# A change to a kernel

A Trainium2 kernel in raw Bass. Each change is traced through the code before it is run; then its result is given, and at the end why.

## The inputs

The reference program's inputs, by name, type and shape:

~~~text
x: float32 [32, 64, 256]
ctx_2048: float32 [32, 64, 256]
mask_1xSxS2_ff0: float32 [1, 64, 64]
L0_attn_Wq: float32 [256, 256]
L0_attn_Wk: float32 [256, 128]
L0_attn_Wv: float32 [256, 128]
L0_attn_Wo: float32 [256, 256]
L0_attn_lam_q1: float32 [8]
L0_attn_lam_k1: float32 [8]
L0_attn_lam_q2: float32 [8]
L0_attn_lam_k2: float32 [8]
L0_attn_g: float32 [16]
L0_xattn_W: float32 [64, 64]
L0_ffn_select_weight: float32 [8, 256, 8]
L0_ffn_select_mean_diff: float32 [8, 256]
L0_ffn_imp_center: float32 [8]
L0_ffn_imp_slope: float32 [8]
L0_ffn_lora_update: float32 [8, 256, 8]
L0_ffn_lora_degen: float32 [8, 256, 8]
L0_ffn_bias_w: float32 [8, 256]
L0_ffn_debias_w: float32 [8, 256]
L1_attn_A_log: float32 [32]
L1_attn_D: float32 [32]
L1_attn_B_w: float32 [64, 256]
L1_attn_B_b: float32 [64]
L1_attn_C_w: float32 [64, 256]
L1_attn_C_b: float32 [64]
L1_attn_dt_w: float32 [32, 256]
L1_attn_dt_b: float32 [32]
L1_attn_out_w: float32 [256, 256]
L1_attn_out_b: float32 [256]
L1_xattn_Wq: float32 [256, 2048]
L1_xattn_bq: float32 [2048]
L1_xattn_Wk: float32 [256, 512]
L1_xattn_bk: float32 [512]
L1_xattn_Wv: float32 [256, 512]
L1_xattn_bv: float32 [512]
L1_xattn_Wo: float32 [2048, 256]
L1_xattn_qn_w: float32 [128]
L1_xattn_kn_w: float32 [128]
L1_ffn_Wg: float32 [8, 256, 256]
L1_ffn_Wu: float32 [8, 256, 256]
L1_ffn_Wd: float32 [8, 256, 256]
L1_ffn_Ga: float32 [2, 256, 64]
L1_ffn_Gb: float32 [2, 64, 256]
L1_ffn_Ua: float32 [2, 256, 64]
L1_ffn_Ub: float32 [2, 64, 256]
L1_ffn_Da: float32 [2, 256, 64]
L1_ffn_Db: float32 [2, 64, 256]
L1_ffn_Wr: float32 [256, 8]
L1_ffn_temperature: float32 [1]
~~~

## The kernel

This version passes the check below. Parts that the changes do not touch are left out, as marked.

~~~python
import math
from contextlib import ExitStack
import numpy as np
import concourse.bass as bass
from concourse import mybir
F32 = mybir.dt.float32
F32R = mybir.dt.float32r
BF16 = mybir.dt.bfloat16
ALU = mybir.AluOpType
ACT = mybir.ActivationFunctionType
AX = mybir.AxisListType
P = 128
BATCH, SEQ, E = 32, 64, 256
TILES = BATCH * SEQ // P
# ... lines 15 to 28 left out
    def sb(self, name, shape, dtype=F32):
        return self.ctx.enter_context(self.nc.sbuf_tensor(name, shape, dtype))
    def sem(self, name):
        self.semaphores.append(self.nc.alloc_semaphore(name=name))
        return self.semaphores[-1]
# ... lines 34 to 44 left out
class RowNorm:
    def __init__(self, core, stage, scope, count=TILES):
        nc = core.nc
        sb = lambda name, shape: scope.enter_context(nc.sbuf_tensor(f"{stage}_{name}", shape, F32))
        self.core, self.count = core, count
        self.sum2, self.half = sb("sum2", [P, count]), sb("half", [P, count])
        self.spread, self.mean = sb("spread", [P, count]), sb("mean", [P, count])
        self.var, self.log_var = sb("var", [P, count]), sb("log_var", [P, count])
        self.rstd = sb("rstd", [P, count])
# ... lines 54 to 58 left out
    def on_vector(self, dve):
# ... lines 60 to 65 left out
        nc.vector.tensor_scalar(self.mean[:], self.sum2[:], 0.5, None, ALU.mult).then_inc(self.moments, 1)
# ... lines 67 to 69 left out
    def on_scalar(self, act):
        nc = self.core.nc
        act.wait_ge(self.var_ready, 1)
        nc.scalar.activation(self.log_var[:], self.var[:], ACT.Ln, bias=self.eps[:]).then_inc(self.log_ready, 1)
        act.wait_ge(self.log_ready, 1)
        nc.scalar.activation(self.rstd[:], self.log_var[:], ACT.Exp, scale=-0.5).then_inc(self.ready, 1)
    def normalise(self, out, t):
        return self.core.nc.vector.tensor_scalar(
            out, self.core.x[:, t, :], self.mean[:, bass.ts(t, 1)], self.rstd[:, bass.ts(t, 1)],
            ALU.subtract, ALU.mult)
# ... lines 80 to 82 left out
        self.core = core
# ... lines 84 to 90 left out
        core, tiles = self.core, self.groups()[g]
# ... lines 92 to 95 left out
        core, tiles = self.core, self.groups()[g]
# ... lines 97 to 100 left out
C_HEADS, C_HD = 8, 8
HALF_HEADS = C_HEADS // 2
PARTS = 3
K_TERMS = (0, 0, 0, 1, 1, 2)
TERMS = len(K_TERMS)
MAX_ROW = TERMS * C_HD
STACK_ROWS = MAX_ROW + PARTS
LANES, LANE = 2, 64
RING = 4
V_COLS = 32
SELU_SCALE, SELU_ALPHA = 1.0507009873554805, 1.6732632423543772
def head_at(place):
    return place % LANES * HALF_HEADS + place // LANES
class FeatureStacks:
    def __init__(self, core, scope):
        sb = lambda name, shape, dt=F32: scope.enter_context(core.nc.sbuf_tensor(f"stacks_{name}", shape, dt))
        self.dram = core.dram
        self.zeros = sb("zeros", [P, E])
        self.parts = sb("parts", [P, RING, PARTS, E], BF16)
        self.q_stack = sb("q_stack", [P, RING, 2, HALF_HEADS, E], BF16)
        self.k_stack = sb("k_stack", [P, RING, 2, HALF_HEADS, E], BF16)
    def store(self, sp, name, tile, term, part):
        to = self.dram[name].rearrange("(a d) g f -> a g d f", d=C_HD)[term, bass.ts(tile, 2 * C_HEADS)]
        return sp.dma_start(to, part)
    def load(self, sp, name, stack, tile, slot, done):
        of = self.dram[name][:, bass.ts(tile, 2 * C_HEADS), :].rearrange("p (b l h) f -> p b l (h f)", b=2, l=LANES)
        for lane in range(LANES):
            sp.dma_start(stack[LANE * lane:LANE * lane + MAX_ROW, slot].rearrange("p b h f -> p b (h f)"), of[:, :, lane]).then_inc(done, 16)
    def load_q(self, sp, tile, slot, done):
        of = self.dram["q_parts"][:, bass.ts(tile, 2 * C_HEADS), :].rearrange("p (b l h) f -> p b l (h f)", b=2, l=LANES)
        for lane in range(LANES):
            first = LANE * lane
            for a in range(PARTS):
                count = (PARTS - a) * C_HD
                sp.dma_start(self.q_stack[first:first + count, slot].rearrange("p b h f -> p b (h f)"), of[0:count, :, lane]).then_inc(done, 16)
                first += count
    def load_k(self, sp, tile, slot, done):
        self.load(sp, "k_parts", self.k_stack, tile, slot, done)
D_HEADS, D_KV_HEADS, D_HD = 16, 8, 8
D_DV = 2 * D_HD
LAMBDA_INIT = 0.8 - 0.6 * math.exp(-0.3 * 12)
RMS_EPS = 1e-6
def differential_attention(core, stacks):
    nc, dram, ps, ident = core.nc, core.dram, core.psum, core.ident
    with ExitStack() as scope:
        sb = lambda name, shape, dt=F32: scope.enter_context(nc.sbuf_tensor(f"da_{name}", shape, dt))
        sem = lambda name: core.sem(f"da_{name}")
        first_rows, ln, lead_ln = FirstRows(core), RowNorm(core, "da", scope), RowNorm(core, "da_lead", scope, RING)
        w_qk = sb("w_qk", [P, KC, 6 * P])
        w_v = sb("w_v", [P, KC, P])
        w_o = sb("w_o", [P, KC, E])
        gain = sb("gain", [P, 1])
        rotary = sb("rotary", [P, 2, 3 * P])
        head_mask = sb("head_mask", [P, D_HEADS // 2])
        causal = sb("causal", [P, 8 * SEQ], BF16)
        causal_rows = sb("causal_rows", [P, P], BF16)
# ... lines 157 to 162 stand in the diff
        kept = sb("kept", [P, TILES, 2, P])
        values = sb("values", [P, 2, D_KV_HEADS, 64])
        top = sb("top", [P, 2, D_HEADS])
        probs = sb("probs", [P, 2, D_HEADS * SEQ])
        probsT = sb("probsT", [P, 2, D_HEADS * SEQ])
        headsT = sb("headsT", [P, 1024])
        inv = sb("inv", [P, 2, D_HEADS])
        part0, part1 = sb("part0", [P, E]), sb("part1", [P, E])
        attn, squares, scaled = sb("attn", [P, E]), sb("squares", [P, E]), sb("scaled", [P, E])
        square_sum, rms_log, rms_inv = sb("square_sum", [P, D_HEADS]), sb("rms_log", [P, D_HEADS]), sb("rms_inv", [P, D_HEADS])
        attnT = sb("attnT", [P, E])
        first_ln = RowNorm(core, "first", scope, RING)
        context = sb("context", [P, TILES, E])
        k_parts, k_rest = sb("k_parts", [P, TILES, PARTS, E], BF16), sb("k_rest", [P, E])
        q_rows, q_rest = sb("q_rows", [P, RING, E]), sb("q_rest", [P, E])
        loaded = sem("loaded")
        consts_set, lam_ready, lam_dots, lam_exps, wo_scaled, lam_steps = (
            sem(n) for n in ("consts_set", "lam_ready", "lam_dots", "lam_exps", "wo_scaled", "lam_steps"))
        xn_ready, xT_psum, xT_ready, v_projected, projected, v_kept, rot_parts, rot_ready, values_ready, keys_ready = (
            sem(n) for n in ("xn_ready", "xT_psum", "xT_ready", "v_projected", "projected", "v_kept", "rot_parts", "rot_ready", "values_ready", "keys_ready"))
        scored, top_raw, top_ready, shifted, exp_done, probsT_psum, probsT_ready = (
            core.sems("da_" + n, 2) for n in ("scored", "top_raw", "top_ready", "shifted", "exp_done", "probsT_psum", "probsT_ready"))
        heads_psum, headsT_ready, heads_rows, inv_ready, parts_ready, attn_ready, squares_ready, square_sums = (
            sem(n) for n in ("heads_psum", "headsT_ready", "heads_rows", "inv_ready", "parts_ready", "attn_ready", "squares_ready", "square_sums"))
        rms_logs, rms_ready, scaled_ready, attnT_psum, attnT_ready, out_psum, x_ready, stats_done = (
            sem(n) for n in ("rms_logs", "rms_ready", "scaled_ready", "attnT_psum", "attnT_ready", "out_psum", "x_ready", "stats_done"))
        context_loaded = core.sems("da_context_loaded", TILES // RING)
        ones_loaded, zeros_set, k_highs, k_step, k_split, k_stored = (
# ... lines 191 to 197 stand in the diff
        def pipeline(eng, turn):
            first, last = 1, TILES - 3
            for t in range(-3, first):
                turn(t, lambda k: 0 <= k < TILES)
            with eng.Fori(first, NORM_TURN) as t:
                turn(t, lambda k: True)
            for t in range(NORM_TURN, NORM_TURN + 4):
                turn(t, lambda k: True)
            with eng.Fori(NORM_TURN + 4, last) as t:
                turn(t, lambda k: True)
            for t in range(last, TILES + 1):
                turn(t, lambda k: 0 <= k < TILES)
        def started(t, first):
            return not isinstance(t, int) or t >= first
        def at(t, turn):
            return isinstance(t, int) and t == turn
        @block.sync
        def _(sp):
            first_rows.load(sp, 0)
            first_rows.load_ident(sp)
            for out, src in ((w_qk[:], chunked(dram["da_w_qk"])), (w_v[:], chunked(dram["da_w_v"]))):
                sp.dma_start(out, src).then_inc(projection_loaded, 16)
            for g in range(1, first_rows.PARTS):
                first_rows.load(sp, g)
            for out, src in ((rotary[:], dram["rotary"]),
                             (head_mask[:], dram["da_head_mask"]), (causal[:], dram["causal"]), (causal_rows[:], dram["causal_rows"]),
                             (lam_in[:], dram["da_lam"]), (w_o[:], chunked(dram["da_w_o"])), (gain[:], dram["da_gain"]),
                             ):
                sp.dma_start(out, src).then_inc(loaded, 16)
            for g in range(0, TILES, RING):
                rows = dram["ctx"].rearrange("(t p) e -> p t e", p=P)[:, g:g + RING, :]
                sp.dma_start(context[:, g:g + RING], rows).then_inc(context_loaded[g // RING], 16)
            for lane in range(LANES):
                sp.dma_start(stacks.k_stack[LANE * lane + MAX_ROW:LANE * lane + STACK_ROWS].rearrange("p r b h f -> p (r b h f)"), dram["fa_ones"]).then_inc(ones_loaded, 16)
            def store_keys(n):
                sp.wait_ge(k_split, n + 1)
                for term, a in enumerate(K_TERMS):
                    stacks.store(sp, "k_parts", n, term, k_parts[:, n, a]).then_inc(k_stored, 16)
            STORED = TILES - RING
            with sp.Fori(0, STORED) as n:
                store_keys(n)
            for n in range(RING):
                sp.wait_ge(q_split, n + 1)
                for a in range(PARTS):
                    stacks.store(sp, "q_parts", n, a, stacks.parts[:, n, a]).then_inc(q_stored, 16)
            sp.wait_ge(k_stored, 16 * TERMS * STORED)
            for n in range(RING):
                sp.wait_ge(q_stored, 16 * PARTS * RING)
                stacks.load_q(sp, n, n, stacked)
                stacks.load_k(sp, n, n, stacked)
            for n in range(STORED, TILES):
                store_keys(n)
            for group in context_loaded:
                sp.wait_ge(group, 16)
            sp.wait_ge(projection_loaded, 32)
            sp.wait_ge(stacked, 16 * (LANES + LANES * PARTS) * RING)
# ... lines 254 to 258 left out
        def _(pool):
# ... lines 260 to 274 left out
            def split_queries(n):
                pool.wait_ge(q_highs, n + 1)
                if n:
                    pool.wait_ge(q_split, n)
                nc.gpsimd.tensor_tensor(q_rest[:], q_rows[:, n], stacks.parts[:, n, 0], ALU.subtract).then_inc(q_step, 1)
                pool.wait_ge(q_step, 2 * n + 1)
                nc.gpsimd.tensor_tensor(stacks.parts[:, n, 1], q_rest[:], stacks.zeros[:], ALU.add).then_inc(q_step, 1)
                pool.wait_ge(q_step, 2 * n + 2)
                nc.gpsimd.tensor_tensor(stacks.parts[:, n, 2], q_rest[:], stacks.parts[:, n, 1], ALU.subtract).then_inc(q_split, 1)
            def turn(t, valid):
                if valid(t):
                    pool.wait_ge(v_kept, t + 1)
                    pool.wait_ge(k_split, t + 1)
                    if started(t, 1):
                        pool.wait_ge(heads_psum, 2 * t)
                    if started(t, -1) and valid(t + 1):
                        pool.wait_ge(keys_ready, t + 2)
                    for half in range(2):
                        rows = slice(64 * half, 64 * half + 64)
                        done = nc.gpsimd.tensor_copy(values[rows, :, :, half * 17:half * 17 + D_DV],
                                                     kept[rows, t].rearrange("p b (h d) -> p b h d", d=D_DV))
                    done.then_inc(values_ready, 1)
                if valid(t + 2):
                    pool.wait_ge(rot_ready, t + 3)
                    if valid(t):
                        pool.wait_ge(values_ready, t + 1)
                    nc.gpsimd.tensor_tensor(
                        keys[:], rot[:, None, 2 * P:3 * P].to_broadcast([P, D_HEADS // 2, P]),
                        head_mask[:, :, None].to_broadcast([P, D_HEADS // 2, P]), ALU.mult).then_inc(keys_ready, 1)
                if valid(t + 1):
                    split_keys(t + 1)
                for k in range(2):
                    if at(t, NORM_TURN + 2 + k):
                        split_queries(2 * k)
                        split_queries(2 * k + 1)
                        pool.wait_ge(q_split, 2 * k + 2)
            pipeline(pool, turn)
        @block.scalar
        def _(act):
            act.preload_act_table_set(EXP_LN)
            lead_ln.on_scalar(act)
            def turn(t, valid):
                if isinstance(t, int) and t == -2:
                    act.wait_ge(lam_dots, 1)
                    nc.scalar.activation(lam_exp[:], lam_dot[:], ACT.Exp).then_inc(lam_exps, 1)
                if valid(t - 1):
                    act.wait_ge(attn_ready, t)
                    nc.scalar.activation(squares[:], attn[:], ACT.Square).then_inc(squares_ready, 1)
                def take_probsT(r):
                    for c in range(2):
                        act.wait_ge(probsT_psum[r], 2 * t + (c + 1))
                        nc.scalar.copy(probsT[:, r, c * 512:(c + 1) * 512], ps[:, 6 + c, :]).then_inc(probsT_ready[r], 1)
                def exponentials(r):
                    act.wait_ge(shifted[r], t + 2)
                    nc.scalar.activation(probs[:, r], probs[:, r], ACT.Exp).then_inc(exp_done[r], 1)
                if at(t, 0):
# ... lines 331 to 336 stand in the diff
                    nc.scalar.activation(rms_log[:], square_sum[:], ACT.Ln, bias=rms_eps[:], scale=1.0 / D_DV).then_inc(rms_logs, 1)
                    act.wait_ge(rms_logs, t)
                    nc.scalar.activation(rms_inv[:], rms_log[:], ACT.Exp, scale=-0.5).then_inc(rms_ready, 1)
                if valid(t + 1):
                    exponentials(0)
                if valid(t):
                    for c in range(2):
                        act.wait_ge(heads_psum, 2 * t + (c + 1))
                        nc.scalar.copy(headsT[:, c * 512:(c + 1) * 512], ps[:, c, :]).then_inc(headsT_ready, 1)
                if valid(t - 1):
                    act.wait_ge(attnT_psum, t)
                    nc.scalar.copy(attnT[:], ps[:, 2, 0:E]).then_inc(attnT_ready, 1)
                if valid(t + 3):
                    act.wait_ge(xT_psum, t + 4)
                    nc.scalar.copy(xT[:], ps[:, 3, 0:E]).then_inc(xT_ready, 1)
                if valid(t + 1):
                    exponentials(1)
                if valid(t + 3):
                    act.wait_ge(v_projected, t + 4)
                    for b in range(2):
                        for half in range(2):
                            done = nc.scalar.copy(kept[64 * half:64 * half + 64, t + 3, b, :], ps[64 * b:64 * b + 64, 3, 2 * P:3 * P])
                    done.then_inc(v_kept, 1)
                if valid(t + 1):
                    if at(t, -1):
                        act.wait_ge(context_loaded[0], 16)
                    if at(t, 0):
                        for group in context_loaded[1:]:
                            act.wait_ge(group, 16)
                    nc.scalar.copy(k_parts[:, t + 1, 0], context[:, t + 1]).then_inc(k_highs, 1)
                if at(t, NORM_TURN):
                    first_ln.on_scalar(act)
                if at(t, NORM_TURN + 1):
                    for n in range(RING):
                        act.wait_ge(q_rows_ready, n + 1)
                        nc.scalar.copy(stacks.parts[:, n, 0], q_rows[:, n]).then_inc(q_highs, 1)
            pipeline(act, turn)
        @block.vector
        def _(dve):
            first_rows.stats(dve, 0)
            lead_ln.on_vector(dve)
            nc.vector.memset(rms_eps[:], RMS_EPS)
            dve.wait_ge(lead_ln.ready, 1)
            dve.sem_inc(x_ready, 1)
            by_head = lambda a: a.rearrange("p (h d) -> p h d", d=D_DV)
            scores = [ps[:, 2 + 2 * r:4 + 2 * r, :].rearrange("p b (h s) -> p (b h) s", s=SEQ) for r in range(2)]
            heads = ps[:, 6:8, :].rearrange("p r (g c) -> p r g c", c=64)
            sums = heads[:, :, :, 0:34].rearrange("p r g (h d) -> p r g h d", d=17)[:, :, :, :, D_DV]
            weighted = [heads[:, r, :, 0:34].rearrange("p g (h d) -> p g h d", d=17)[:, :, :, 0:D_DV] for r in range(2)]
            pair = lambda a: a.rearrange("p (g h) -> p g h", h=2)
            quad = lambda a: a.rearrange("p (g h d) -> p g h d", h=2, d=D_DV)
            spread = lambda a: pair(a)[:, :, :, None].to_broadcast([P, D_HEADS // 2, 2, D_DV])
            def lambda_dots():
                dve.wait_ge(loaded, LOADS)
                nc.vector.tensor_tensor(lam_prod[:], lam_in[:, 0:2], lam_in[:, 2:4], ALU.mult).then_inc(lam_steps, 1)
                dve.wait_ge(lam_steps, 1)
                nc.vector.tensor_reduce(lam_dot[:], lam_prod[:], AX.X, ALU.add).then_inc(lam_dots, 1)
                for c in range(KC):
                    nc.vector.tensor_scalar(w_o[:, c], w_o[:, c], gain[:], 1.0 - LAMBDA_INIT, ALU.mult, ALU.mult).then_inc(wo_scaled, 1)
            def lambda_difference():
                dve.wait_ge(lam_exps, 1)
                nc.vector.tensor_tensor(lam[:], lam_exp[:, 0:1], lam_exp[:, 1:2], ALU.subtract).then_inc(lam_steps, 1)
                dve.wait_ge(lam_steps, 2)
                nc.vector.tensor_scalar(minus_lam[:], lam[:], LAMBDA_INIT, -1.0, ALU.add, ALU.mult).then_inc(lam_ready, 1)
            def turn(t, valid):
                def maxima(r):
                    dve.wait_ge(scored[r], t + 2)
                    nc.vector.tensor_reduce(top[:, r], scores[r], AX.X, ALU.max).then_inc(top_raw[r], 1)
                def bound(r):
                    dve.wait_ge(top_raw[r], t + 2)
                    nc.vector.tensor_scalar(top[:, r], top[:, r], FLT_MAX, -FLT_MAX, ALU.min, ALU.max).then_inc(top_ready[r], 1)
                def shift(r):
                    dve.wait_ge(top_ready[r], t + 2)
                    if started(t, 0):
                        dve.wait_ge(probsT_psum[r], 2 * t + 2)
                    nc.vector.scalar_tensor_tensor(
                        probs[:, r].rearrange("p (h s) -> p h s", s=SEQ), scores[r], FLT_MAX,
                        top[:, r, :, None].to_broadcast([P, D_HEADS, SEQ]), ALU.min, ALU.subtract).then_inc(shifted[r], 1)
                if at(t, NORM_TURN + 1):
                    dve.wait_ge(first_ln.ready, 1)
                    nc.vector.tensor_scalar(first_ln.rstd[:], first_ln.rstd[:], C_HD ** -0.5, None, ALU.mult).then_inc(first_scaled, 1)
# ... lines 418 to 427 stand in the diff
                    dve.wait_ge(projected, t + 3)
                    nc.vector.tensor_tensor(rot_b[:], ps[:, 1, 0:3 * P], rotary[:, 1], ALU.mult)
                    nc.vector.tensor_tensor(rot_a[:], ps[:, 0, 0:3 * P], rotary[:, 0], ALU.mult).then_inc(rot_parts, 1)
                if valid(t + 1):
                    maxima(0)
                    bound(0)
                    shift(0)
                if valid(t - 1):
                    dve.wait_ge(squares_ready, t)
                    nc.vector.tensor_reduce(square_sum[:], by_head(squares[:]), AX.X, ALU.add).then_inc(square_sums, 1)
                if valid(t + 1):
                    maxima(1)
                    bound(1)
                if valid(t + 2):
                    dve.wait_ge(rot_parts, t + 3)
                    nc.vector.tensor_tensor(rot[:], rot_a[:], rot_b[:], ALU.add).then_inc(rot_ready, 1)
                if valid(t - 1):
                    dve.wait_ge(rms_ready, t)
                    nc.vector.tensor_tensor(by_head(scaled[:]), by_head(attn[:]), rms_inv[:, :, None].to_broadcast([P, D_HEADS, D_DV]),
                                            ALU.mult).then_inc(scaled_ready, 1)
                if valid(t + 1):
                    shift(1)
                if valid(t):
                    dve.wait_ge(heads_rows, t + 1)
                    nc.vector.reciprocal(inv[:].rearrange("p r (g h) -> p r g h", h=2), sums).then_inc(inv_ready, 1)
                    dve.wait_ge(inv_ready, t + 1)
                    nc.vector.tensor_tensor(quad(part0[:]), weighted[0], spread(inv[:, 0]), ALU.mult)
                    nc.vector.tensor_tensor(quad(part1[:]), weighted[1], spread(inv[:, 1]), ALU.mult).then_inc(parts_ready, 1)
                    if isinstance(t, int) and t == 0:
                        dve.wait_ge(lam_ready, 1)
                    dve.wait_ge(parts_ready, t + 1)
                    nc.vector.scalar_tensor_tensor(attn[:], part1[:], minus_lam[:], part0[:], ALU.mult, ALU.add).then_inc(attn_ready, 1)
                if valid(t - 1):
                    dve.wait_ge(out_psum, t)
                    nc.vector.tensor_tensor(core.x[:, t - 1, :], core.x[:, t - 1, :], ps[:, 2, E:2 * E], ALU.add).then_inc(x_ready, 1)
                    dve.wait_ge(x_ready, t + 1)
                    nc.vector.bn_stats(core.row_stats[:, t - 1, :], core.x[:, t - 1, :]).then_inc(stats_done, 1)
                if at(t, NORM_TURN):
                    dve.wait_ge(stats_done, RING)
                    first_ln.on_vector(dve)
                if isinstance(t, int) and t < 0:
                    first_rows.stats(dve, t + 4)
                if at(t, -1):
# ... lines 471 to 476 stand in the diff
                    lambda_difference()
            pipeline(dve, turn)
            dve.wait_ge(stats_done, TILES)
        @block.tensor
        def _(pe):
            pe.wait_ge(first_rows.ident_loaded, 16)
            def turn(t, valid):
                def score(r):
                    banks = (2 + 2 * r, 3 + 2 * r)
                    for half, bank in enumerate(banks):
                        rows = slice(64 * half, 64 * half + 64)
                        nc.tensor.matmul(ps[:, bank, :], causal_rows[rows], causal[rows], start=True, stop=False, skip_group_check=True)
                    for b in range(2):
                        for half, bank in enumerate(banks):
                            rows = slice(64 * half, 64 * half + 64)
                            done = nc.tensor.matmul(
                                ps[64 * b:64 * b + 64, bank, :], rot[rows, r * P + 64 * b:r * P + 64 * b + 64],
                                keys[rows, :, 64 * b:64 * b + 64], start=False, stop=True, skip_group_check=True)
                    done.then_inc(scored[r], 1)
                def turn_probs(r):
                    pe.wait_ge(exp_done[r], t + 1)
                    for c in range(2):
                        if r == 1:
                            pe.wait_ge(probsT_ready[0], 2 * t + (c + 1))
                        for j in range(4):
                            done = nc.tensor.transpose(ps[:, 6 + c, j * P:(j + 1) * P], probs[:, r, (4 * c + j) * P:(4 * c + j + 1) * P], ident[:])
                        done.then_inc(probsT_psum[r], 1)
                if valid(t + 1):
                    pe.wait_ge(keys_ready, t + 2)
                    if valid(t + 2):
                        pe.wait_ge(v_kept, t + 3)
                    if started(t, 0):
                        pe.wait_ge(shifted[0], t + 1)
                    if started(t, 1):
                        pe.wait_ge(x_ready, t)
                    score(0)
                if valid(t):
                    if started(t, 1):
                        pe.wait_ge(parts_ready, t)
                    turn_probs(0)
                if valid(t + 1):
                    if started(t, 0):
                        pe.wait_ge(shifted[1], t + 1)
                    score(1)
                if valid(t):
                    turn_probs(1)
                    pe.wait_ge(values_ready, t + 1)
                    if valid(t + 2):
                        pe.wait_ge(rot_parts, t + 3)
                    for c in range(2):
                        pe.wait_ge(probsT_ready[1], 2 * t + (c + 1))
                        if started(t, 1):
                            pe.wait_ge(headsT_ready, 2 * t - 1 + c)
                        for b in range(2):
                            for j in range(4 * c, 4 * c + 4):
                                weights = probsT[:].rearrange("p r (j t) -> p r j t", t=P)[:, :, j, 64 * b:64 * b + 64]
# ... lines 533 to 535 left out
                if valid(t - 1):
                    if at(t, TILES):
# ... lines 538 to 546 left out
                if valid(t + 3):
                    pe.wait_ge(xn_ready, t + 4)
# ... lines 549 to 552 left out
                    for c in range(KC):
                        done = nc.tensor.transpose(ps[:, 3, c * P:(c + 1) * P], xn[:, c * P:(c + 1) * P], ident[:])
                    done.then_inc(xT_psum, 1)
# ... lines 556 to 569 left out
                if valid(t + 3):
                    pe.wait_ge(xT_ready, t + 4)
                    if at(t, -3):
                        pe.wait_ge(projection_loaded, 32)
                    if at(t, -2):
# ... lines 575 to 589 left out
def feature_attention(core, stacks):
    nc, dram, ps, ident = core.nc, core.dram, core.psum, core.ident
    with ExitStack() as scope:
        sb = lambda name, shape, dt=F32: scope.enter_context(nc.sbuf_tensor(f"fa_{name}", shape, dt))
        sem = lambda name: core.sem(f"fa_{name}")
        ln = RowNorm(core, "fa", scope)
# ... lines 596 to 638 left out
        def started(t, first):
            return not isinstance(t, int) or t >= first
        @block.sync
        def _(sp):
            sp.dma_start(ident_bf[:], dram["ident_bf"]).then_inc(loaded, 16)
            sp.dma_start(w_out[:], dram["fa_w_out"]).then_inc(loaded, 16)
            def load_context(tile, slot):
                sp.dma_start(context[:, slot], dram["ctx"][bass.ts(tile, P), :]).then_inc(context_ready[slot], 16)
# ... lines 647 to 677 left out
        def _(dve):
# ... lines 679 to 696 left out
            def turn(t, ring, rounds, valid):
                if isinstance(t, int) and t == 0:
                    dve.wait_ge(ln.ready, 1)
                    nc.vector.tensor_scalar(ln.rstd[:], ln.rstd[:], C_HD ** -0.5, None, ALU.mult).then_inc(scaled_rstd, 1)
                    dve.wait_ge(scaled_rstd, 1)
                for b in range(2):
                    for g in range(4):
# ... lines 704 to 706 left out
                        if isinstance(t, int) and t == -1 and (b, g) == (1, 1):
                            ln.on_vector(dve)
                        if g == 0 and b == 0 and valid(t + 3) and started(t, 1):
                            dve.wait_ge(split_done, t)
                            ln.normalise(rows[:], t + 3).then_inc(rows_ready, 1)
# ... lines 712 to 721 left out
        def _(act):
# ... lines 723 to 737 left out
            def turn(t, ring, rounds, valid):
# ... lines 739 to 753 left out
                if valid(t - 1):
# ... lines 755 to 757 left out
                    nc.scalar.activation(below[:], ps[:, 7, E:2 * E], ACT.Relu, scale=-1.0).then_inc(selu_parts, 1)
                    nc.scalar.activation(above[:], ps[:, 7, E:2 * E], ACT.Relu, scale=SELU_SCALE).then_inc(channels_read, 1)
# ... lines 760 to 764 left out
                if valid(t - 1):
# ... lines 766 to 768 left out
                    nc.scalar.activation(exp_below[:], below[:], ACT.Exp, scale=-1.0).then_inc(exp_below_ready, 1)
# ... lines 770 to 775 left out
                if isinstance(t, int) and t == -1:
                    ln.on_scalar(act)
# ... lines 778 to 941 left out
F_N, F_S, F_H = 8, 8, 8
F_SEL, F_UPD = F_N * F_S, F_N * F_H
F_IN = F_SEL + F_N + F_UPD
F_MEAN, F_UPD_AT = F_SEL, F_SEL + F_N
# ... lines 946 to 950 left out
LEVELS = SEQ.bit_length() - 1
# ... lines 952 to 954 left out
class GroupNorm(RowNorm):
# ... lines 956 to 959 left out
    def moments_of(self, dve, g):
# ... lines 961 to 966 left out
        nc.vector.tensor_scalar(self.mean[:, of], self.sum2[:, of], 0.5, None, ALU.mult).then_inc(self.moments, 1)
# ... lines 968 to 970 left out
    def rstd_of(self, act, g):
        nc, of = self.core.nc, slice(g * S_GROUP, (g + 1) * S_GROUP)
        act.wait_ge(self.var_ready, g + 1)
        nc.scalar.activation(self.log_var[:, of], self.var[:, of], ACT.Ln, bias=self.eps[:]).then_inc(self.log_ready, 1)
        act.wait_ge(self.log_ready, g + 1)
        nc.scalar.activation(self.rstd[:, of], self.log_var[:, of], ACT.Exp, scale=-0.5).then_inc(self.ready, 1)
    def offset_of(self, of):
        nc = self.core.nc
        return nc.vector.scalar_tensor_tensor(self.offset[:, of], self.mean[:, of], -1.0, self.rstd[:, of], ALU.mult, ALU.mult)
    def normalise_on_scalar(self, out, t):
        return self.core.nc.scalar.activation(out, self.core.x[:, t, :], ACT.Identity, bias=self.offset[:, t:t + 1], scale=self.rstd[:, t:t + 1])
def selected_state_space(core, staged, w_q_high, w_q_low):
    nc, dram, ps, ident = core.nc, core.dram, core.psum, core.ident
    with ExitStack() as scope:
        sb = lambda name, shape, dt=F32: scope.enter_context(nc.sbuf_tensor(f"fs_{name}", shape, dt))
        sem = lambda name: core.sem(f"fs_{name}")
        lnf, ln = GroupNorm(core, "fs_f", scope), GroupNorm(core, "fs_s", scope)
# ... lines 988 to 1020 left out
        xn_by_dve, xn_by_act, xT_psum, xT_ready, f_projected, proj_ready = (
            sem(n) for n in ("xn_by_dve", "xn_by_act", "xT_psum", "xT_ready", "f_projected", "proj_ready"))
# ... lines 1023 to 1040 left out
        XT_BANK, F_BANK, DT_BANK, BACK_BANK, SPANS_BANK, TURNED_BANK, SCORES_BANK, SHIFT_BANK = 0, 2, 3, 4, 4, 6, 6, 7
# ... lines 1042 to 1060 left out
        def started(t, first):
            return not isinstance(t, int) or t >= first
# ... lines 1063 to 1132 left out
        def _(act):
# ... lines 1134 to 1137 left out
            def keep_xT(u):
# ... lines 1139 to 1143 left out
                for c in range(KC):
                    act.wait_ge(xT_psum, KC * u + c + 1)
# ... lines 1146 to 1159 left out
            def normalise(g):
                act.wait_ge(ln.offsets, g + 1)
                for t in tiles_of(g):
                    ln.normalise_on_scalar(xn_kept[:, t, :], t).then_inc(xn_kept_ready, 1)
            def biased_bc(g):
# ... lines 1165 to 1167 left out
                nc.scalar.activation(b_rows[:, g % 2], ps[0:S_STATE, bc_bank(g), :], ACT.Identity, bias=bias_bc[0:S_STATE]).then_inc(bc_ready, 1)
                nc.scalar.activation(c_rows[:, g % 2], ps[S_STATE:2 * S_STATE, bc_bank(g), :], ACT.Identity, bias=bias_bc[S_STATE:2 * S_STATE]).then_inc(bc_ready, 1)
            def softplus_tail(g):
                act.wait_ge(soft_abs, g + 1)
                nc.scalar.activation(dt_tail[:, of_group(g)], dt_tail[:, of_group(g)], ACT.Exp, scale=-1.0).then_inc(tail_exp, 1)
                act.wait_ge(tail_exp, g + 1)
                nc.scalar.activation(dt_tail[:, of_group(g)], dt_tail[:, of_group(g)], ACT.Ln, bias=1.0).then_inc(tail_log, 1)
# ... lines 1175 to 1189 left out
            nc.scalar.activation(lnf.log_var[:], lnf.var[:], ACT.Ln, bias=lnf.eps[:]).then_inc(lnf.log_ready, 1)
            act.wait_ge(lnf.log_ready, 1)
            nc.scalar.activation(lnf.rstd[:], lnf.log_var[:], ACT.Exp, scale=-0.5).then_inc(lnf.ready, 1)
# ... lines 1193 to 1206 left out
            ln.rstd_of(act, 0)
            normalise(0)
            keep_turned(3)
            ln.rstd_of(act, 1)
            act.wait_ge(weights_loaded, WEIGHT_LOADS)
            keep_xT(4)
            normalise(1)
            ln.rstd_of(act, 2)
            biased_bc(0)
            keep_xT(5)
            normalise(2)
# ... lines 1218 to 1220 left out
            ln.rstd_of(act, 3)
            normalise(3)
# ... lines 1223 to 1246 left out
        def _(dve):
            def rows_for_update(g):
                for t in tiles_of(g):
                    lnf.normalise(xn_kept[:, t, :], t).then_inc(xn_by_dve, 1)
            def shift_terms():
                dve.wait_ge(f_loaded, F_LOADS)
                for c in range(KC):
                    mean = w_in[:, c, F_MEAN:F_MEAN + F_N]
                    nc.vector.tensor_tensor(by_update(shift_parts[:, c, 0:F_SEL], F_S), by_update(w_in[:, c, 0:F_SEL], F_S),
                                            mean[:, :, None].to_broadcast([P, F_N, F_S]), ALU.mult).then_inc(shift_step, 1)
                    nc.vector.scalar_tensor_tensor(shift_parts[:, c, F_MEAN:F_MEAN + F_N], mean, 0.5, mean, ALU.mult, ALU.mult).then_inc(shift_step, 1)
# ... lines 1258 to 1267 left out
            def lengths():
                nc.vector.tensor_tensor(length[:], lnf.rstd[:], lnf.rstd[:], ALU.mult).then_inc(length_step, 1)
                dve.wait_ge(length_step, 1)
                nc.vector.scalar_tensor_tensor(length[:], length[:], float(E), lnf.var[:], ALU.mult, ALU.mult).then_inc(length_step, 1)
            def gates(h):
# ... lines 1273 to 1302 left out
                nc.vector.tensor_tensor(keep[:, of], keep[:, of], lnf.rstd[:, of], ALU.mult).then_inc(gate_step, 1)
                dve.wait_ge(gate_step, base + 13)
                nc.vector.tensor_reduce(pick[:, of], gate[:], AX.X, ALU.max).then_inc(gate_step, 1)
                nc.vector.scalar_tensor_tensor(move[:, of], lnf.mean[:, of], -1.0, keep[:, of], ALU.mult, ALU.mult).then_inc(moves, 1)
# ... lines 1307 to 1314 left out
            def update(g):
                for t in tiles_of(g):
                    dve.wait_ge(back, 2 * g + t % S_GROUP // 2 + 1)
                    at = t % 2 * E
                    nc.vector.scalar_tensor_tensor(core.x[:, t, :], core.x[:, t, :], keep[:, t:t + 1], ps[:, BACK_BANK + t % S_GROUP // 2, at:at + E],
                                                   ALU.mult, ALU.add).then_inc(x_moved, 1)
            def new_moments(g):
# ... lines 1322 to 1325 left out
                ln.moments_of(dve, g)
            def offsets(g):
                dve.wait_ge(ln.ready, g + 1)
                ln.offset_of(of_group(g)).then_inc(ln.offsets, 1)
# ... lines 1330 to 1362 left out
            nc.vector.memset(ln.eps[:], LN_EPS).then_inc(ln.eps_set, 1)
# ... lines 1364 to 1369 left out
            nc.vector.tensor_scalar(lnf.mean[:], lnf.sum2[:], 0.5, None, ALU.mult).then_inc(lnf.moments, 1)
# ... lines 1371 to 1439 left out
        def _(pe):
            def turn_rows(u):
# ... lines 1442 to 1448 left out
                for c in range(KC):
# ... lines 1450 to 1453 left out
                    done.then_inc(xT_psum, 1)
# ... lines 1455 to 1459 left out
            def project_update(g):
                pe.wait_ge(xT_ready, KC * (g + 1))
                for k in range(2):
                    if g >= 2:
                        pe.wait_ge(proj_ready, 2 * (g - 2) + k + 1)
                    for at in range(2):
                        u = 2 * k + at
                        for c in range(KC):
                            done = nc.tensor.matmul(ps[:, update_bank(g) + k, at * F_IN:(at + 1) * F_IN], xT[:, g % 2, c, u * P:(u + 1) * P], w_in[:, c],
# ... lines 1469 to 1477 left out
            def back_rows(g):
# ... lines 1479 to 1481 left out
                for k in range(2):
                    if g >= 1:
                        pe.wait_ge(x_moved, S_GROUP * (g - 1) + 2 * (k + 1))
                    for at in range(2):
                        u = 2 * k + at
                        done = nc.tensor.matmul(ps[:, BACK_BANK + k, at * E:(at + 1) * E], chosenT[:, g % 2, u * P:(u + 1) * P], w_back[0:F_ROWS],
# ... lines 1488 to 1515 left out
            def span(g):
# ... lines 1517 to 1521 left out
                for m in range(LEVELS):
                    k, at = SPANS_BANK + m // (LEVELS // 2), m % (LEVELS // 2)
                    done = nc.tensor.matmul(ps[:, k, at * P:(at + 1) * P], spans[:, m], dA[:, of_group(g)].rearrange("p t h -> p (t h)"), start=True, stop=True)
# ... lines 1525 to 1599 left out
G_HEADS, G_KV, G_HD = 16, 4, 128
# ... lines 1601 to 1607 left out
def grouped_attention(core, raw, w_q_high, w_q_low):
    nc, dram, ps, ident = core.nc, core.dram, core.psum, core.ident
    with ExitStack() as scope:
        sb = lambda name, shape, dt=F32: scope.enter_context(nc.sbuf_tensor(f"ga_{name}", shape, dt))
        sem = lambda name: core.sem(f"ga_{name}")
        ln = RowNorm(core, "ga", scope)
# ... lines 1614 to 1620 left out
        xn, ctxT = sb("xn", [P, E]), sb("ctxT", [P, KC, P])
# ... lines 1622 to 1640 left out
        ctx_ready, ctx_highs, ctx_lows, xn_ready, xT_psum, xT_highs, xT_ready = (
            sem(n) for n in ("ctx_ready", "ctx_highs", "ctx_lows", "xn_ready", "xT_psum", "xT_highs", "xT_ready"))
# ... lines 1643 to 1668 left out
        def started(t, first):
            return not isinstance(t, int) or t >= first
        @block.sync
        def _(sp):
# ... lines 1673 to 1680 left out
            mask_rows = bass.AP(dram["mask"].tensor, 0, [[0, 2], [SEQ, SEQ], [1, SEQ]])
            sp.dma_start(mask[:], mask_rows).then_inc(loaded, 16)
            sp.dma_start(raw[:].rearrange("p (h e) -> p h e", e=E), chunked(dram["ga_w_o"])).then_inc(w_o_loaded, 16)
            with sp.Fori(1, TILES) as n:
                sp.wait_ge(ctx_lows, n)
                sp.dma_start(ctxT[:], ctx_rows[:, :, bass.ts(n, P)]).then_inc(ctx_ready, 16)
# ... lines 1687 to 1731 left out
        def _(act):
            ln.on_scalar(act)
# ... lines 1734 to 1736 left out
            def query_rms(n, half):
                heads = slice(HALF * half, HALF * (half + 1))
                act.wait_ge(q_sums, 2 * n + (half + 1))
                nc.scalar.activation(q_log[:, heads], q_sum[:, heads], ACT.Ln, bias=rms_eps[:], scale=1.0 / G_HD).then_inc(q_logs, 1)
                act.wait_ge(q_logs, 2 * n + (half + 1))
                nc.scalar.activation(q_inv[:, heads], q_log[:, heads], ACT.Exp, scale=-0.5).then_inc(q_invs, 1)
            def take_mixed(n, j):
                act.wait_ge(mixed_psum, 2 * n + (j // 2 + 1))
                nc.scalar.activation(mixed_rows(mixedT_high, j), mixed_of(j).rearrange("p b (h t) -> p b h t", h=G_GROUP), ACT.Identity, bias=bias_v[:, j:j + 1]).then_inc(mixed_highs, 1)
# ... lines 1746 to 1753 left out
            def turn(t, valid):
# ... lines 1755 to 1761 left out
                if valid(t):
                    act.wait_ge(scored, t + 1)
                    act.wait_ge(k_invs, t + 1)
                    for j in range(G_KV):
                        done = nc.scalar.activation(scoresT[:, j * E:(j + 1) * E], ps[:, 6 + j // 2, (j % 2) * E:(j % 2 + 1) * E], ACT.Copy,
                                                    scale=k_inv[:, j:j + 1])
# ... lines 1768 to 1778 left out
                if valid(t + 1):
                    act.wait_ge(k_sums, t + 2)
                    nc.scalar.activation(k_log[:], k_sum[:], ACT.Ln, bias=rms_eps[:], scale=1.0 / G_HD).then_inc(k_logs, 1)
                    act.wait_ge(k_logs, t + 2)
                    nc.scalar.activation(k_inv[:], k_log[:], ACT.Exp, scale=-0.5).then_inc(k_invs, 1)
# ... lines 1784 to 1797 left out
                if valid(t + 1):
# ... lines 1799 to 1802 left out
                    nc.scalar.activation(kT[:], ps[:, 2, :], ACT.Copy, scale=gain[:]).then_inc(kT_ready, 1)
                if valid(t + 2):
                    act.wait_ge(xT_psum, t + 3)
# ... lines 1806 to 1822 left out
        def _(dve):
            ln.on_vector(dve)
            nc.vector.memset(rms_eps[:], RMS_EPS).then_inc(consts_set, 1)
            dve.wait_ge(ln.ready, 1)
# ... lines 1827 to 1859 left out
            def turn(t, valid):
                if isinstance(t, int) and t == LAST:
                    mask_scores(t, 0)
                if valid(t + 2):
                    ln.normalise(xn[:], t + 2).then_inc(xn_ready, 1)
# ... lines 1865 to 1921 left out
        def _(pe):
# ... lines 1923 to 1930 left out
            def mix(n, pair):
                bank = 4 if pair else 6
                for j in (2 * pair, 2 * pair + 1):
                    of, columns, at = slice(j * G_HD, (j + 1) * G_HD), slice(j * E, (j + 1) * E), slice((j % 2) * E, (j % 2 + 1) * E)
                    for k, (value, prob) in enumerate(((values_high, probsT_high), (values_low, probsT_high), (values_high, probsT_low))):
                        for b in range(2):
                            half = slice(SEQ * b, SEQ * b + SEQ)
                            done = nc.tensor.matmul(ps[:, bank + b, at], value[half, of], prob[half, columns], start=(k == 0), stop=(k == 2))
# ... lines 1939 to 1959 left out
            def turn(t, valid):
# ... lines 1961 to 2032 left out
                if valid(t + 2):
                    pe.wait_ge(xn_ready, t + 3)
                    for c in range(KC):
                        done = nc.tensor.transpose(ps[:, 7, c * P:(c + 1) * P], xn[:, c * P:(c + 1) * P], ident[:])
                    done.then_inc(xT_psum, 1)
# ... lines 2038 to 2060 left out
def mixture(core):
    nc, dram, ps, ident = core.nc, core.dram, core.psum, core.ident
    with ExitStack() as scope:
        sb = lambda name, shape, dt=F32: scope.enter_context(nc.sbuf_tensor(f"mo_{name}", shape, dt))
        sem = lambda name: core.sem(f"mo_{name}")
        ln = RowNorm(core, "mo", scope)
        RAW, RING, LAG, MATRICES = 2, 2, 2, 3
# ... lines 2068 to 2074 left out
        xn, xT = sb("xn", [P, 4, 2, E]), sb("xT", [P, 4, KC, 2 * P])
# ... lines 2076 to 2085 left out
        loaded, lora_loaded, xn_ready, xT_psum, xT_ready, xT_highs, xT_lows, routed, logits_ready, route_step, inverted = (
            sem(n) for n in ("loaded", "lora_loaded", "xn_ready", "xT_psum", "xT_ready", "xT_highs", "xT_lows", "routed",
# ... lines 2088 to 2151 left out
        def _(act):
            ln.on_scalar(act)
            def keep_xT(p):
                act.wait_ge(xT_psum, p + 1)
# ... lines 2156 to 2188 left out
            for s in range(STEPS):
# ... lines 2190 to 2211 left out
                if s == 6:
                    act.wait_ge(dists, 1)
                    nc.scalar.activation(near[:], dist[:], ACT.Exp, scale=-1.0 / FALLBACK_WIDTH).then_inc(near_exp, 1)
                    nc.scalar.activation(dist[:], dist[:], ACT.Exp, scale=-1.0 / ZONE_WIDTH).then_inc(zone_exp, 1)
# ... lines 2216 to 2220 left out
        def _(dve):
            across = lambda a: a[:, :, None].to_broadcast([P, TILES, M_EXPERTS])
            every = lambda a: a[:, None, :].to_broadcast([P, TILES, M_EXPERTS])
            def normalise(p):
                if p >= 4:
                    dve.wait_ge(xT_psum, p - 3)
                for u in range(2):
                    ln.normalise(xn[:, p % 4, u], 2 * p + u).then_inc(xn_ready, 1)
            def x_high(p):
                dve.wait_ge(xT_psum, p + 1)
# ... lines 2231 to 2345 left out
            ln.on_vector(dve)
            dve.wait_ge(ln.ready, 1)
            normalise(0)
# ... lines 2349 to 2353 left out
            normalise(1)
            first_low(DOWN)
            normalise(2)
            normalise(3)
            x_high(1)
            for s in range(STEPS):
# ... lines 2360 to 2369 left out
                if s < 2:
                    normalise(2 * s + 4)
                    normalise(2 * s + 5)
# ... lines 2373 to 2378 left out
        def _(pe):
            def turn_x(p):
                pe.wait_ge(xn_ready, 2 * p + 2)
# ... lines 2382 to 2384 left out
                for u in range(2):
                    for c in range(KC):
                        done = nc.tensor.transpose(ps[:, TURN_BANK + p % 2, c * 2 * P + u * P:c * 2 * P + (u + 1) * P],
                                                   xn[:, p % 4, u, c * P:(c + 1) * P], ident[:])
                done.then_inc(xT_psum, 1)
# ... lines 2390 to 2482 left out
        core = Core(nc, ctx, dram)
# ... lines 2484 to 2495 left out
def rotary_tables():
# ... lines 2497 to 2500 left out
    scale = np.float32(D_HD ** -0.5)
    return np.stack([np.concatenate([t * scale, t * scale, t], axis=1) for t in (cos, sin)], axis=1).astype(np.float32)
# ... lines 2503 to 2580 left out
~~~

## The check

Each version is built for the chip and then run in the instruction-level simulator with its race detector on. The run must end, and the outputs must be finite and agree with the reference within bounds. A version can fail by a data race, a semaphore race, a deadlock, NaN or inf, wrong values, a read of memory that it has not written, or a refusal by the build. The simulator fills memory that was never written with NaN and refuses most reads of bytes that still belong to an earlier tile.

## Change 1, to the kernel above

~~~diff
--- before.py
+++ after.py
@@ -157,6 +157,7 @@
         lam_in = sb("lam_in", [P, 4, D_HD])
         lam_prod, lam_dot, lam_exp, lam, minus_lam = sb("lam_prod", [P, 2, D_HD]), sb("lam_dot", [P, 2]), sb("lam_exp", [P, 2]), sb("lam", [P, 1]), sb("minus_lam", [P, 1])
         rms_eps = sb("rms_eps", [P, 1])
+        ln_offset = sb("ln_offset", [P, TILES])
         xn, xT = sb("xn", [P, E]), sb("xT", [P, E])
         rot_a, rot_b, rot = sb("rot_a", [P, 3 * P]), sb("rot_b", [P, 3 * P]), sb("rot", [P, 3 * P])
         keys = sb("keys", [P, D_HEADS // 2, P])
@@ -191,7 +192,7 @@
             sem(n) for n in ("ones_loaded", "zeros_set", "k_highs", "k_step", "k_split", "k_stored"))
         first_scaled, q_rows_ready, q_highs, q_step, q_split, q_stored, stacked = (
             sem(n) for n in ("first_scaled", "q_rows_ready", "q_highs", "q_step", "q_split", "q_stored", "stacked"))
-        projection_loaded = sem("projection_loaded")
+        projection_loaded, ln_offset_ready = sem("projection_loaded"), sem("ln_offset_ready")
         LOADS = 7 * 16
         NORM_TURN = 6
         block = scope.enter_context(nc.Block())
@@ -331,6 +332,12 @@
                     ln.on_scalar(act)
                 if valid(t):
                     take_probsT(0)
+                    if valid(t + 3) and started(t, 1):
+                        if at(t, 1):
+                            act.wait_ge(ln_offset_ready, 1)
+                        act.wait_ge(xT_psum, t + 3)
+                        nc.scalar.activation(xn[:], core.x[:, t + 3, :], ACT.Identity, bias=ln_offset[:, bass.ts(t + 3, 1)],
+                                             scale=ln.rstd[:, bass.ts(t + 3, 1)]).then_inc(xn_ready, 1)
                     take_probsT(1)
                 if valid(t - 1):
                     act.wait_ge(square_sums, t)
@@ -418,10 +425,10 @@
                     dve.wait_ge(first_scaled, 1)
                     for n in range(RING):
                         first_ln.normalise(q_rows[:, n], n).then_inc(q_rows_ready, 1)
-                if valid(t + 3):
+                if valid(t + 3) and not started(t, 1):
                     if started(t, -2):
                         dve.wait_ge(xT_psum, t + 3)
-                    (ln if started(t, 1) else lead_ln).normalise(xn[:], t + 3).then_inc(xn_ready, 1)
+                    lead_ln.normalise(xn[:], t + 3).then_inc(xn_ready, 1)
                 if valid(t + 2):
                     if started(t, -1):
                         dve.wait_ge(rot_ready, t + 2)
@@ -471,6 +478,7 @@
                     ln.on_vector(dve)
                 if at(t, 0):
                     dve.wait_ge(ln.ready, 1)
+                    nc.vector.scalar_tensor_tensor(ln_offset[:], ln.mean[:], -1.0, ln.rstd[:], ALU.mult, ALU.mult).then_inc(ln_offset_ready, 1)
                 if isinstance(t, int) and t == -3:
                     lambda_dots()
                 if isinstance(t, int) and t == -1:
~~~

### Trace

1. The hunks in order.
   - Hunk 1 adds the SBUF tensor `ln_offset`, [P, 16] F32, 64 bytes per partition.
   - Hunk 2 adds the semaphore `ln_offset_ready`.
   - Hunk 3 puts an ACT `Identity` activation between `take_probsT(0)` and `take_probsT(1)`, guarded by `valid(t + 3) and started(t, 1)`. It reads `core.x[:, t + 3]`, `ln_offset` and `ln.rstd`, writes `xn` and increments `xn_ready`. It waits on `xT_psum`, and under `at(t, 1)` on `ln_offset_ready`.
   - Hunk 4 limits the DVE normalise to turns that are not `started(t, 1)`, always with `lead_ln`.
   - Hunk 5 adds the DVE write of `ln_offset` in turn 0, after `dve.wait_ge(ln.ready, 1)`.

2. Operands. The new activation has SBUF input and output, with [P, 1] bias and scale, the form that `normalise_on_scalar` uses. The arithmetic is x·rstd + (−mean·rstd), which equals (x − mean)·rstd. The DVE write takes two SBUF tensors at full partitions and F32. The shapes [P, 16] agree with `RowNorm`'s default count TILES = 16. The growth is 64 bytes, so no space sum is needed. Nothing is illegal here.

3. Counts of `xn_ready`. DVE normalises in turns −3, −2, −1 and 0, which gives 1, 2, 3 and 4. ACT should give 5 in turn 1, and PE waits `xn_ready >= t + 4` = 5 there. In turn 12 ACT handles tile 15 and gives 16; PE waits for 16. In turn 13 `valid(16)` is false for all engines. Could ACT's increment overtake a DVE one? ACT first waits `xT_psum >= t + 3` = 4, which PE raises only after seeing `xn_ready >= 4`. All four DVE increments precede it, so two engines sharing the semaphore is closed by that wait.

4. Reuse of `xn`. In turn 1 ACT overwrites tile 3's rows after `xT_psum >= 4`, that is after PE's last transpose of tile 3. In turn 7 the wait is 10, the count after tile 9's transposes, and tile 10 is written. The overwrite is ordered.

5. Deadlock. ACT in turn 1 needs `probsT_psum[0]` 3 and 4, which PE gives in `turn_probs(0)`, earlier in its turn than the wait on `xn_ready`. PE's later `turn_probs(1)` needs `probsT_ready[0]` for both chunks, which ACT issues before the new activation, and `exp_done[1] >= 2` from ACT turn 0. ACT's xT_psum wait needs PE turn 0 only. No cycle appears in the printed lines.

6. Which turns emit the wait on `ln_offset_ready`? The code is `if at(t, 1): act.wait_ge(ln_offset_ready, 1)`, and `at` is `return isinstance(t, int) and t == turn`. In `pipeline`, `first, last = 1, TILES - 3`, so `range(-3, first)` gives Python integers −3, −2, −1, 0. Then `with eng.Fori(first, NORM_TURN) as t` covers 1 to 5 with a runtime value. The next integers are 6, 7, 8, 9; `Fori(10, 13)` follows, and then integers 13 to 16. The integer 1 never reaches `turn`. In the loop `started(t, 1)` is true because `not isinstance(t, int)` holds, so the activation is emitted, while `at(t, 1)` is false, so the wait is not. No instruction waits on `ln_offset_ready` at all.

7. Does another chain order the read in turn 1 behind the DVE write? The write stands near the end of DVE turn 0, after `attn_ready` and `parts_ready` reach 1. ACT's waits up to the activation in turn 1 are:
   - `attn_ready >= 1`: incremented in DVE turn 0 by an instruction before the `ln_offset` write.
   - `probsT_psum[0] >= 3` and `>= 4`: from PE's turn 1. Before these transposes PE waits `keys_ready >= 3`, `v_kept >= 3`, `shifted[0] >= 2`, `x_ready >= 1`, `parts_ready >= 1` and `exp_done[0] >= 2`.
   - `xT_psum >= 4`: from PE turn 0.

8. Sources of those PE conditions. `keys_ready` 3 is Pool turn 0, on `rot_ready >= 3`, DVE turn 0 before the write. `shifted[0]` 2 is DVE turn 0's `shift(0)`, also before it. `x_ready` 1 is the initial `dve.sem_inc(x_ready, 1)`. `parts_ready` 1 precedes `attn`. `exp_done[0]` 2 is ACT turn 0. Some PE projection lines are left out, yet PE turn 0 must produce `projected` 4, which DVE turn 1 awaits for its rotary products, so PE turn 0 cannot be held by DVE's subsequent products. Every visible edge starts before the new write.

9. The other operands. `core.x[:, 4]` is loaded before the DVE statistics of turns −3 to −1, which lead to `var_ready`, on which ACT waits in `ln.on_scalar`; that read is ordered. `ln.rstd` is written by ACT itself with `ln.ready`, whose waiter is DVE just before the `ln_offset` write. With the return wait absent, that completion is not carried back to ACT through `ln_offset_ready` either. The Trainium skill's VectorE page reports that an engine's queue order does not by itself make a same-engine read-after-write safe, with ScalarE's scale operand as one example, though intervening instructions exist here.

10. Is the pair a real conflict? DVE writes all 16 columns of `ln_offset`; ACT in turn 1 reads column 4 as bias. The Trainium skill's overview says that engines have independent instruction streams and synchronize only through semaphores. ACT does a square and two PSUM copies first, so timing may often favour the write, giving finite right values, but no edge guarantees it.

11. Weighing. Shapes, counts, `xn` reuse and progress hold. The fault is the unemitted wait, present on every schedule as a missing order between DVE's write and ACT's first read of `ln_offset`. Reading before the write is only possible under unlucky timing, while the race detector can see the unordered pair even when the write comes first. The forecast is a data race on `ln_offset`.

Verdict before the run: it fails with a data race (chance of passing: 5 in 100).

### Result

The version failed with a data race.

~~~text
RaceCondition: Single-core race (core 0)
READ(da_ln_offset) without proper synchronization with prior op WRITE(da_ln_offset) which is DVE instruction #67, but this READ is only synchronized with DVE instructions through #66.
Prior Instruction I-1128 : DVE TensorScalarPtr wait:S[da_ln_ready]>=1 out=[dt.float32@da_ln_offset_set:[[16, 128], [1, 16]]] in=[dt.float32@da_mean_set:[[16, 128], [1, 16]], -1, dt.float32@da_rstd_set:[[16, 128], [1, 16]]] op0=AluOpType.mult reverse0=False op1=AluOpType.mult reverse1=False apply_transpose=False is_tensor_scalar_addr=False is_scalar_tensor_tensor=True is_tensor_tensor_scan=False negate_second_output=False  update:S[da_ln_offset_ready]++1
Current Instruction I-620 : ACT Activation out=[dt.float32@da_xn_set:[[256, 128], [1, 256]]] in=[dt.float32@x_set:R[Activation_tmp_612][[4096, 128], [1, 256]], dt.float32@da_ln_offset_set:R[Activation_tmp_616][[16, 128], [1, 1]], dt.float32@da_rstd_set:R[Activation_tmp_618][[16, 128], [1, 1]], 0] func=ActivationFunctionType.Identity  update:S[da_xn_ready]++1
~~~

## Trying a fix

Step 6 of the trace found this: `at(t, 1)` is false inside `Fori(1, NORM_TURN)`, so the wait on `ln_offset_ready` is never emitted. The message matches: I-620, the ACT read, is ordered only through DVE #66, while the write I-1128 is DVE #67. The wait must be emitted unconditionally.

~~~diff
--- before.py
+++ after.py
@@ -334,6 +334,5 @@
                     take_probsT(0)
                     if valid(t + 3) and started(t, 1):
-                        if at(t, 1):
-                            act.wait_ge(ln_offset_ready, 1)
+                        act.wait_ge(ln_offset_ready, 1)
                         act.wait_ge(xT_psum, t + 3)
                         nc.scalar.activation(xn[:], core.x[:, t + 3, :], ACT.Identity, bias=ln_offset[:, bass.ts(t + 3, 1)],
~~~

Each ACT turn from 1 to 12 now waits for `ln_offset_ready` to reach 1, its only increment, so every bias read follows the DVE write. That write follows `ln.ready`, which also covers the ACT-written `rstd`. DVE turn 0 needs only PE and ACT turn 0, so no cycle appears. No space is added. The remaining risk is an order in left-out PE lines that the former DVE normalise supplied. Chance of passing: 88 in 100.

The patched version passed the check.

The run confirms the order on `ln_offset` in the simulator; the patched version was not run on a chip. The patch cures the fault and keeps the whole change. "The wait must be emitted unconditionally" is too strong: one emission before the first read is enough if what the DVE write needs from ACT comes before it, for example at the end of ACT's integer turn 0. "DVE turn 0 needs only PE and ACT turn 0" is false: PE turn 0 also waits for `values_ready` 1, from Pool turn 0.

## Why change 1 failed

The rule is in the code: `at` needs a Python integer, while `started` also accepts a runtime turn. Before the change DVE normalised these tiles itself, after `dve.wait_ge(ln.ready, 1)` in turn 0, so ACT read no offset. The Trainium skill's overview says that engines synchronize only through semaphores.

On a chip. ACT could read stale bytes as the bias if it arrived first; such a run was not made.

The trace in hindsight. Step 6 decided it, by listing which turns reach `turn` as integers; steps 7 and 8 then excluded the other chains.

Step 7 is false in one number: it says PE waits "`v_kept >= 3`" in turn 1, but `pe.wait_ge(v_kept, t + 3)` gives 4 there. That count is reached in ACT's own turn 0, so no edge from the DVE write appears and the finding stands.

Step 8 rested partly on left-out projection lines; the message bears out its conclusion for `ln_offset`. Step 9's doubt about ACT's own `ln.rstd` is not settled by the message. In the patched version the new wait covers it too, because DVE waits `ln.ready` before the write.

To carry over. When a one-time wait is guarded by an integer turn test in a software pipeline, check that this turn is a Python integer and not a value of a `Fori` loop, where the guard drops the wait while the guarded read is still emitted.
